# Pre-norm transformer block: linear attention and top-2 expert feed-forward

A Trainium2 kernel in raw Bass, and a series of changes to it. Each change is traced through the code, then its result is given.

The kernel first normalizes each of eight batches and projects it to q, k and v, with q and k split into high and low parts that the sync queue stacks for the feature matmuls. Then `batches` runs 16 units per batch: the tensor engine makes features in `feat_ps`, the scalar engine takes the exponential, the vector engine finishes the ELU, and the tail of the batch before (attention output, projection, second normalization) is woven into the same units. Last come the routing and the expert loop, which sums all eight gated experts into `qk_ps` for groups of 512 tokens. Each engine has one program, and counting semaphores order every buffer, including each PSUM bank shared by several users such as `ta_ps` and `qk_ps`.

## The reference

~~~python
import numpy as np
import jax
import jax.numpy as jnp
def _softmax(x, axis=-1):
    return jax.nn.softmax(x, axis=axis)
def _gelu(x):
    return jax.nn.gelu(x, approximate=True)
def _silu(x):
    return jax.nn.silu(x)
def _sigmoid(x):
    return jax.nn.sigmoid(x)
def _layernorm(x, axis=-1, eps=1e-05):
    m = jnp.mean(x, axis=axis, keepdims=True)
    v = jnp.var(x, axis=axis, keepdims=True)
    return (x - m) / jnp.sqrt(v + eps)
def _scatter_add(tgt, idx, src, axis=0):
    return tgt.at[idx].add(src)
def _segment_sum(src, seg, n):
    return jax.ops.segment_sum(src, seg, n)
kernel_name = 'mk_seq_preln_d1_jaxref_r8_72a439'
def setup_inputs(seed: int=0):
    np.random.seed(seed)
    _w = jnp.asarray
    def _L0_attn_setup():
        import jax, jax.numpy as jnp
        import numpy as np
        B, N, D = (4, 512, 128)
        H, F = (16, 128)
        HD = D // H
        key = jax.random.key(seed)
        k1, k2, k3, k4, k5 = jax.random.split(key, 5)
        x = jax.random.normal(k1, (B, N, D), dtype=jnp.float32)
        W_qkv = jax.random.normal(k2, (3 * D, D), dtype=jnp.float32) * np.sqrt(2.0 / D)
        proj = jax.random.normal(k3, (H, HD, F), dtype=jnp.float32) / np.sqrt(HD)
        W_out = jax.random.normal(k4, (D, D), dtype=jnp.float32) * np.sqrt(2.0 / D)
        b_out = jnp.zeros((D,), dtype=jnp.float32)
        return {'x': x, 'W_qkv': W_qkv, 'proj': proj, 'W_out': W_out, 'b_out': b_out}
    _L0_attn_in = _L0_attn_setup()
    def _L0_ffn_setup():
        import jax, jax.numpy as jnp
        import numpy as np
        EMBED_DIM = 128
        HIDDEN_DIM = 512
        NUM_EXPERTS = 8
        TOP_K = 2
        key = jax.random.key(seed)
        ks = jax.random.split(key, 4)
        std1 = float(np.sqrt(2.0 / EMBED_DIM))
        std2 = float(np.sqrt(2.0 / HIDDEN_DIM))
        x = jax.random.normal(ks[0], (1, 256, EMBED_DIM), dtype=jnp.float32)
        w_router = jax.random.normal(ks[1], (EMBED_DIM, NUM_EXPERTS), dtype=jnp.float32) * 0.02
        w1 = jax.random.normal(ks[2], (NUM_EXPERTS, EMBED_DIM, HIDDEN_DIM), dtype=jnp.float32) * std1
        b1 = jnp.zeros((NUM_EXPERTS, HIDDEN_DIM), dtype=jnp.float32)
        w2 = jax.random.normal(ks[3], (NUM_EXPERTS, HIDDEN_DIM, EMBED_DIM), dtype=jnp.float32) * std2
        b2 = jnp.zeros((NUM_EXPERTS, EMBED_DIM), dtype=jnp.float32)
        return {'x': x, 'w_router': w_router, 'w1': w1, 'b1': b1, 'w2': w2, 'b2': b2}
    _L0_ffn_in = _L0_ffn_setup()
    _d = {'L0_attn_x': _L0_attn_in['x'], 'L0_attn_W_qkv': _L0_attn_in['W_qkv'], 'L0_attn_proj': _L0_attn_in['proj'], 'L0_attn_W_out': _L0_attn_in['W_out'], 'L0_attn_b_out': _L0_attn_in['b_out'], 'L0_ffn_w_router': _L0_ffn_in['w_router'], 'L0_ffn_w1': _L0_ffn_in['w1'], 'L0_ffn_b1': _L0_ffn_in['b1'], 'L0_ffn_w2': _L0_ffn_in['w2'], 'L0_ffn_b2': _L0_ffn_in['b2']}
    _x0 = _d['L0_attn_x']
    _d['L0_attn_x'] = jax.random.normal(jax.random.fold_in(jax.random.key(seed), 1), (8, 256, 128), dtype=_x0.dtype)
    del _x0
    return _d
def reference(L0_attn_x, L0_attn_W_qkv, L0_attn_proj, L0_attn_W_out, L0_attn_b_out, L0_ffn_w_router, L0_ffn_w1, L0_ffn_b1, L0_ffn_w2, L0_ffn_b2):
    def _L0_attn_ref(x, W_qkv, proj, W_out, b_out):
        import jax, jax.numpy as jnp
        import numpy as np
        B, N, D = (4, 512, 128)
        H, F = (16, 128)
        HD = D // H
        b, n, d = x.shape
        qkv = x @ W_qkv.T
        q, k, v = jnp.split(qkv, 3, axis=-1)
        reshp = lambda t: t.reshape(b, n, H, HD).transpose(0, 2, 1, 3)
        q, k, v = (reshp(q), reshp(k), reshp(v))
        q_p = jax.nn.elu(jnp.einsum('bhnd,hdf->bhnf', q, proj)) + 1.0
        k_p = jax.nn.elu(jnp.einsum('bhnd,hdf->bhnf', k, proj)) + 1.0
        kv = jnp.einsum('bhnf,bhnd->bhfd', k_p, v)
        attn = jnp.einsum('bhnf,bhfd->bhnd', q_p, kv)
        k_sum = k_p.sum(axis=2)
        z = 1.0 / (jnp.einsum('bhnf,bhf->bhn', q_p, k_sum) + 1e-08)
        attn = attn * z[..., None]
        attn = attn.transpose(0, 2, 1, 3).reshape(b, n, d)
        return attn @ W_out.T + b_out
    def _L0_ffn_ref(x, w_router, w1, b1, w2, b2):
        import jax, jax.numpy as jnp
        import numpy as np
        EMBED_DIM = 128
        HIDDEN_DIM = 512
        NUM_EXPERTS = 8
        TOP_K = 2
        orig_shape = x.shape
        xf = x.reshape(-1, EMBED_DIM)
        logits = xf @ w_router
        probs = jax.nn.softmax(logits, axis=-1)
        topk_w, topk_idx = jax.lax.top_k(probs, TOP_K)
        mask = jax.nn.one_hot(topk_idx, NUM_EXPERTS, dtype=xf.dtype)
        weights = jnp.sum(topk_w[..., None] * mask, axis=1)
        h = jnp.einsum('te,ieh->tih', xf, w1) + b1
        h = jax.nn.gelu(h)
        out = jnp.einsum('tih,ihe->tie', h, w2) + b2
        out = jnp.sum(out * weights[..., None], axis=1)
        return out.reshape(orig_shape)
    x = L0_attn_x
    x = x + _L0_attn_ref(_layernorm(x, axis=-1), L0_attn_W_qkv, L0_attn_proj, L0_attn_W_out, L0_attn_b_out)
    x = x + _L0_ffn_ref(_layernorm(x, axis=-1), L0_ffn_w_router, L0_ffn_w1, L0_ffn_b1, L0_ffn_w2, L0_ffn_b2)
    return x
_drawn_inputs = setup_inputs
def setup_inputs(seed=0):
    import zlib
    import numpy as np
    out = dict(_drawn_inputs(seed))
    spreads = {'L0_attn_b_out': (0.0, 0.1), 'L0_ffn_b1': (0.0, 0.377), 'L0_ffn_b2': (0.0, 0.378)}
    factors = {}
    for name, (base, spread) in spreads.items():
        noise = np.random.default_rng([zlib.crc32(name.encode()), seed]).standard_normal(out[name].shape)
        drawn = base * np.exp(spread * noise) if base else spread * noise
        out[name] = jnp.asarray(drawn.astype(out[name].dtype))
    for name, factor in factors.items():
        out[name] = (out[name] * factor).astype(out[name].dtype)
    return out
~~~

## The kernel

This version passes the check below.

~~~python
from contextlib import ExitStack
import concourse.bass as bass
from concourse import mybir
F32 = mybir.dt.float32
F32R = mybir.dt.float32r
U32 = mybir.dt.uint32
ALU = mybir.AluOpType
ACT = mybir.ActivationFunctionType
AX = mybir.AxisListType
P = 128
D = 128
B, N = 8, 256
T = B * N // P
TPB = N // P
H, HD, F = 16, 8, 128
G = 4
HG = H // G
KS = 97
U = 16
RING = 4
FR = 8
VW = HD + 1
E, HID = 8, 512
C = HID // P
GT = 512
NG = T * P // GT
EPS = 1e-5
def build(nc, x, wqkvT, proj3, woT, bout, wr, w1, b1, w2, b2, ident, expert_no, pick, out):
    with ExitStack() as ctx:
        def sb(name, shape, dt=F32):
            return ctx.enter_context(nc.sbuf_tensor(name, shape, dt))
        def ps(name, shape):
            return ctx.enter_context(nc.psum_tensor(name, shape, F32))
        def sem(name):
            return ctx.enter_context(nc.semaphore(name))
        ident_s = sb("ident_s", [P, P])
        wqkvT_s = sb("wqkvT_s", [D, 3 * D])
        woT_s = sb("woT_s", [D, D])
        bout_s = sb("bout_s", [1, D])
        ones_row = sb("ones_row", [1, P])
        proj_raw = sb("proj_raw", [96, H * F])
        proj_st = sb("proj_st", [KS, H * F], F32R)
        wr_s = sb("wr_s", [D, E])
        w1_s = sb("w1_s", [D, E, HID])
        w2_s = sb("w2_s", [P, E, C, D])
        b1_s = sb("b1_s", [P, E, C])
        b2_s = sb("b2_s", [E, D])
        expert_no_s = sb("expert_no_s", [P, E])
        pick_s = sb("pick_s", [E, E, P])
        half_neg = sb("half_neg", [P, 2])
        x_all = sb("x_all", [P, T, D])
        xn = sb("xn", [P, 2, TPB, D])
        stats = sb("stats", [P, 2, TPB, 6])
        mv = sb("mv", [P, 2, TPB, 2])
        rstd = sb("rstd", [P, 2, TPB])
        xnT = sb("xnT", [D, 2, N])
        qk_hi = sb("qk_hi", [D, 2, T * P], F32R)
        qk_lo = sb("qk_lo", [D, 2, T * P], F32R)
        v_ext = sb("v_ext", [P, T, H, VW])
        stack = sb("stack", [KS, 2, G, 2, N], F32R)
        exps = sb("exps", [P, RING, 512])
        feats = sb("feats", [P, FR, 512])
        kv = sb("kv", [F, 2, H * VW])
        rden = sb("rden", [P, TPB * H])
        attn = sb("attn", [P, TPB, D])
        attnT = sb("attnT", [D, N])
        x1 = sb("x1", [P, T, D])
        xn2 = sb("xn2", [P, TPB, D])
        xn2T = sb("xn2T", [D, T * P])
        lmax = sb("lmax", [P, T])
        lexp = sb("lexp", [P, T, E])
        lsum = sb("lsum", [P, T])
        probs = sb("probs", [P, T, E])
        top8 = sb("top8", [P, T, 8])
        topi = sb("topi", [P, T, 8], U32)
        topf = sb("topf", [P, T, 2])
        chosen = sb("chosen", [P, 2, T, E])
        gate = sb("gate", [P, T, E])
        gateT = sb("gateT", [E, T * P])
        gel = sb("gel", [P, 4, GT])
        gs = sb("gs", [P, 4, GT])
        yT = sb("yT", [D, GT])
        res = sb("res", [P, GT // P, D])
        feat_ps = ps("feat_ps", [P, RING, 512])
        ta_ps = ps("ta_ps", [P, 2, 256])
        qk_ps = ps("qk_ps", [P, 512])
        kv_ps = ps("kv_ps", [P, 512])
        at_ps = ps("at_ps", [P, 512])
        kv_p = kv_ps[:, 0:H * VW]
        y_p = qk_ps[:, 0:TPB * D]
        consts_in = sem("consts_in")
        projw_in = sem("projw_in")
        ffw_in = sem("ffw_in")
        x_in = sem("x_in")
        set_up = sem("set_up")
        proj_split = sem("proj_split")
        ln_stats = sem("ln_stats")
        ln_mv = sem("ln_mv")
        ln_veps = sem("ln_veps")
        ln_rstd = sem("ln_rstd")
        ln_xn = sem("ln_xn")
        xnT_ps = sem("xnT_ps")
        xnT_sb = sem("xnT_sb")
        qk_mm = sem("qk_mm")
        v_mm = sem("v_mm")
        hi_done = sem("hi_done")
        lo_done = sem("lo_done")
        v_done = sem("v_done")
        stack_in = [sem("stack_in_even"), sem("stack_in_odd")]
        feat_mm = sem("feat_mm")
        exp_done = sem("exp_done")
        feat_done = sem("feat_done")
        feat_used = sem("feat_used")
        kv_sb = sem("kv_sb")
        den_done = sem("den_done")
        rden_done = sem("rden_done")
        attn_done = sem("attn_done")
        attnT_ps = sem("attnT_ps")
        attnT_sb = sem("attnT_sb")
        y_mm = sem("y_mm")
        x1_done = sem("x1_done")
        l2_stats = sem("l2_stats")
        l2_mv = sem("l2_mv")
        l2_veps = sem("l2_veps")
        l2_rstd = sem("l2_rstd")
        l2_xn = sem("l2_xn")
        xn2T_ps = sem("xn2T_ps")
        xn2T_sb = sem("xn2T_sb")
        logit_mm = sem("logit_mm")
        route = sem("route")
        lexp_done = sem("lexp_done")
        gateT_ps = sem("gateT_ps")
        gateT_sb = sem("gateT_sb")
        hid_mm = sem("hid_mm")
        gelu_done = sem("gelu_done")
        wb_mm = sem("wb_mm")
        gs_done = sem("gs_done")
        ex_mm = sem("ex_mm")
        yT_sb = sem("yT_sb")
        back_ps = sem("back_ps")
        res_done = sem("res_done")
        stored = sem("stored")
        dve_met, pool_met, sp_met = sem("dve_met"), sem("pool_met"), sem("sp_met")
        lg_all = qk_ps[:, 0:T * E].rearrange("p (t e) -> p t e", e=E)
        block = ctx.enter_context(nc.Block())
        @block.sync
        def _(sp):
            xt = x.rearrange("(t p) d -> p t d", p=P)
            sp.dma_start(x_all[:, 0:4, :], xt[:, 0:4, :]).then_inc(x_in, 16)
            sp.dma_start(ident_s[:], ident).then_inc(consts_in, 16)
            sp.dma_start(wqkvT_s[:], wqkvT).then_inc(consts_in, 16)
            sp.dma_start(woT_s[:], woT).then_inc(consts_in, 16)
            sp.dma_start(bout_s[:], bout).then_inc(consts_in, 16)
            sp.dma_start(proj_raw[:], proj3).then_inc(projw_in, 16)
            sp.dma_start(x_all[:, 4:T, :], xt[:, 4:T, :]).then_inc(x_in, 16)
            sp.dma_start(wr_s[:], wr).then_inc(consts_in, 16)
            sp.dma_start(expert_no_s[:], expert_no).then_inc(consts_in, 16)
            sp.dma_start(pick_s[:], pick).then_inc(consts_in, 16)
            sp.dma_start(w1_s[:], w1.rearrange("e d h -> d e h")).then_inc(ffw_in, 16)
            sp.dma_start(w2_s[:], w2.rearrange("e (c p) d -> p e c d", p=P)).then_inc(ffw_in, 16)
            sp.dma_start(b1_s[:], b1).then_inc(ffw_in, 16)
            sp.dma_start(b2_s[:], b2).then_inc(ffw_in, 16)
            hi_v = qk_hi[:].bitcast(F32).rearrange("p s (b n) -> p s b n", n=N)
            lo_v = qk_lo[:].bitcast(F32).rearrange("p s (b n) -> p s b n", n=N)
            st = stack[:].bitcast(F32)
            def stack_batch(b, k):
                for g in range(G):
                    rows = slice(32 * g, 32 * g + 32)
                    for at, src in ((0, hi_v), (32, lo_v), (64, hi_v)):
                        sp.dma_start(st[at:at + 32, k, g, :, :], src[rows, :, b, :]).then_inc(stack_in[k], 16)
            for b in range(2):
                sp.wait_ge(hi_done, b + 1)
                sp.wait_ge(lo_done, b + 1)
                stack_batch(b, b)
            with sp.Fori(1, B // 2) as i:
                for k in range(2):
                    sp.wait_ge(feat_mm, i * (2 * U) + (k - 1) * U)
                    sp.sem_inc(sp_met)
                    sp.wait_ge(hi_done, i * 2 + (k + 1))
                    sp.sem_inc(sp_met)
                    sp.wait_ge(lo_done, i * 2 + (k + 1))
                    sp.sem_inc(sp_met)
                    hv = qk_hi[:].bitcast(F32).rearrange("p s (i k n) -> p s i k n", n=N, k=2)
                    lv = qk_lo[:].bitcast(F32).rearrange("p s (i k n) -> p s i k n", n=N, k=2)
                    for g in range(G):
                        rows = slice(32 * g, 32 * g + 32)
                        for at, src in ((0, hv), (32, lv), (64, hv)):
                            sp.dma_start(st[at:at + 32, k, g, :, :], src[rows, :, i, k, :]).then_inc(stack_in[k], 16)
            ot = out.rearrange("(g t p) d -> g p t d", p=P, t=GT // P)
            for g in range(NG):
                sp.wait_ge(res_done, g + 1)
                sp.dma_start(ot[g], res[:]).then_inc(stored, 16)
                sp.wait_ge(stored, 16 * (g + 1))
        @block.gpsimd
        def _(pool):
            pool.memset(ones_row[:], 1.0).then_inc(set_up, 1)
            pool.memset(half_neg[:], -0.5).then_inc(set_up, 1)
            pool.memset(v_ext[:, :, :, HD:VW], 1.0).then_inc(set_up, 1)
            pool.wait_ge(set_up, 5)
            def rstd_of(b, k, m_sem, v_sem, r_sem):
                pool.wait_ge(m_sem, b * 2 + 2)
                pool.sem_inc(pool_met)
                pool.tensor_scalar(rstd[:, k, :], mv[:, k, :, 1], EPS, None, ALU.add).then_inc(v_sem, 1)
                pool.wait_ge(v_sem, b + 1)
                pool.tensor_tensor(rstd[:, k, :], rstd[:, k, :], half_neg[:], ALU.pow).then_inc(r_sem, 1)
            with pool.Fori(0, B // 2) as i:
                for k in range(2):
                    rstd_of(i * 2 + k, k, ln_mv, ln_veps, ln_rstd)
            with pool.Fori(0, B // 2) as i:
                for k in range(2):
                    rstd_of(i * 2 + k, k, l2_mv, l2_veps, l2_rstd)
        def is_first(b):
            return isinstance(b, int) and b == 0
        def pairs(eng, body):
            body(0, 0, 0)
            body(1, 0, 1)
            with eng.Fori(1, B // 2) as i:
                body(i * 2, i, 0)
                body(i * 2 + 1, i, 1)
        def batches(eng, body):
            body(0, 0, 0, True, False)
            with eng.Fori(0, B // 2 - 1) as i:
                body(i * 2 + 1, 1, i, True, True)
                body(i * 2 + 2, 0, i + 1, True, True)
            body(B - 1, 1, B // 2 - 1, True, True)
            body(B, 0, B // 2, False, True)
        x_v = x_all[:].rearrange("p (i k) d -> p i (k d)", k=2)
        x1_v = x1[:].rearrange("p (i k) d -> p i (k d)", k=2)
        xn2T_v = xn2T[:].rearrange("p (b n) -> p b n", n=N)
        def at(view, b):
            return view[:, b, :]
        @block.vector
        def _(dve):
            dve.memset(stack[96:97, :, :, :, :].bitcast(F32), 1.0).then_inc(set_up, 1)
            dve.memset(proj_st[96:97, :].bitcast(F32), 1.0).then_inc(set_up, 1)
            dve.wait_ge(projw_in, 16)
            dve.tensor_copy(proj_st[0:96, :], proj_raw[:]).then_inc(proj_split, 1)
            dve.wait_ge(proj_split, 1)
            dve.tensor_tensor(proj_st[64:96, :], proj_raw[64:96, :], proj_st[64:96, :].bitcast(F32),
                              ALU.subtract).then_inc(proj_split, 1)
            xs = x_all[:].rearrange("p (i k j) d -> p i k j d", k=2, j=TPB)
            hi_s = qk_hi[:].rearrange("p s (i k n) -> p s i k n", k=2, n=N)
            lo_s = qk_lo[:].rearrange("p s (i k n) -> p s i k n", k=2, n=N)
            def lo_part(b, i, k):
                dve.wait_ge(hi_done, b + 1)
                dve.tensor_tensor(lo_s[:, :, i, k, :], qk_ps[:].rearrange("p (s n) -> p s n", s=2),
                                  hi_s[:, :, i, k, :].bitcast(F32), ALU.subtract).then_inc(lo_done, 1)
            dve.wait_ge(x_in, 32)
            def norm(b, i, k):
                for j in range(TPB):
                    dve.bn_stats(stats[:, k, j, :], xs[:, i, k, j, :]).then_inc(ln_stats, 1)
                for j in range(TPB):
                    dve.wait_ge(ln_stats, b * 2 + (j + 1))
                    dve.sem_inc(dve_met)
                    dve.bn_aggr(mv[:, k, j, :], stats[:, k, j, :]).then_inc(ln_mv, 1)
                dve.wait_ge(ln_rstd, b + 1)
                if not is_first(b):
                    dve.wait_ge(xnT_ps, b)
                for j in range(TPB):
                    dve.tensor_scalar(xn[:, k, j, :], xs[:, i, k, j, :], mv[:, k, j, 0:1], rstd[:, k, j:j + 1],
                                      ALU.subtract, ALU.mult).then_inc(ln_xn, 1)
                lo_part(b, i, k)
            pairs(dve, norm)
            def body(b, k, r, units, tail):
                for u in range(U if units else 0):
                    dve.wait_ge(exp_done, b * U + (u + 1))
                    if not (isinstance(b, int) and b * U + u < FR):
                        dve.wait_ge(feat_used, b * U + (u + 1 - FR))
                    dve.scalar_tensor_tensor(out=feats[:, u % FR, :], in0=exps[:, u % RING, :], scalar=1.0,
                                             in1=feat_ps[:, u % RING, :], op0=ALU.min, op1=ALU.max
                                             ).then_inc(feat_done, 1)
                    if tail:
                        piece(b, k, u)
                if not units:
                    for u in range(U):
                        piece(b, k, u)
            def piece(b, k, u):
                kp = 1 - k
                ap = at_ps[:, 0:TPB * H * VW].rearrange("p (t v) -> p t v", v=VW)
                if u == 5:
                    dve.wait_ge(feat_used, b * U)
                    dve.tensor_scalar(rden[:], ap[:, :, HD], 1e-8, None, ALU.add).then_inc(den_done, 1)
                    dve.wait_ge(den_done, b)
                    dve.reciprocal(rden[:], rden[:]).then_inc(rden_done, 1)
                    dve.wait_ge(rden_done, b)
                    dve.tensor_tensor(attn[:].rearrange("p j (h d) -> p (j h) d", d=HD), ap[:, :, 0:HD],
                                      rden[:].rearrange("p (t o) -> p t o", o=1).to_broadcast((P, TPB * H, HD)),
                                      ALU.mult).then_inc(attn_done, 1)
                if u == 9:
                    dve.wait_ge(y_mm, b)
                    dve.tensor_tensor(at(x1_v, b - 1), y_p, at(x_v, b - 1), ALU.add).then_inc(x1_done, 1)
                    dve.wait_ge(x1_done, b)
                    dve.sem_inc(dve_met)
                    xv = at(x1_v, b - 1).rearrange("p (j d) -> p j d", j=TPB)
                    for j in range(TPB):
                        dve.bn_stats(stats[:, k, j, :], xv[:, j, :]).then_inc(l2_stats, 1)
                if u == 10:
                    for j in range(TPB):
                        dve.wait_ge(l2_stats, b * 2 + (j - 1))
                        dve.sem_inc(dve_met)
                        dve.bn_aggr(mv[:, kp, j, :], stats[:, k, j, :]).then_inc(l2_mv, 1)
                if u == 12:
                    dve.wait_ge(l2_rstd, b)
                    xv = at(x1_v, b - 1).rearrange("p (j d) -> p j d", j=TPB)
                    for j in range(TPB):
                        dve.tensor_scalar(xn2[:, j, :], xv[:, j, :], mv[:, kp, j, 0:1], rstd[:, kp, j:j + 1],
                                          ALU.subtract, ALU.mult).then_inc(l2_xn, 1)
            batches(dve, body)
            dve.wait_ge(logit_mm, T)
            step = 0
            def link(ins):
                nonlocal step
                step += 1
                ins.then_inc(route, 1)
                dve.wait_ge(route, step)
            link(dve.tensor_reduce(lmax[:], lg_all, AX.X, ALU.max))
            bc = lambda t: t.rearrange("p (t o) -> p t o", o=1).to_broadcast((P, T, E))
            link(dve.tensor_tensor(lexp[:], lg_all, bc(lmax[:]), ALU.subtract))
            dve.wait_ge(lexp_done, 1)
            link(dve.tensor_reduce(lsum[:], lexp[:], AX.X, ALU.add))
            link(dve.reciprocal(lsum[:], lsum[:]))
            link(dve.tensor_tensor(probs[:], lexp[:], bc(lsum[:]), ALU.mult))
            for t in range(T):
                ins = dve.max(top8[:, t, :], probs[:, t, :])
            link(ins)
            for t in range(T):
                ins = dve.max_index(topi[:, t, :], top8[:, t, :], probs[:, t, :])
            link(ins)
            link(dve.tensor_copy(topf[:], topi[:, :, 0:2]))
            en = expert_no_s[:].rearrange("p (o e) -> p o e", o=1).to_broadcast((P, T, E))
            for r in range(2):
                link(dve.tensor_tensor(chosen[:, r, :, :], en,
                                       topf[:, :, r:r + 1].to_broadcast((P, T, E)), ALU.is_equal))
            link(dve.tensor_tensor(chosen[:, 0, :, :], chosen[:, 0, :, :], chosen[:, 1, :, :], ALU.add))
            link(dve.tensor_tensor(gate[:], probs[:], chosen[:, 0, :, :], ALU.mult))
            dve.wait_ge(ffw_in, 64)
            for g in range(NG):
                n = g * E
                for e in range(E):
                    for c in range(C):
                        m = (n + e) * C + c
                        dve.wait_ge(gelu_done, m + 1)
                        dve.wait_ge(wb_mm, n + e + 1)
                        if m >= 4:
                            dve.wait_ge(ex_mm, m - 3)
                        dve.tensor_tensor(gs[:, c, :], gel[:, c, :], at_ps[:], ALU.mult).then_inc(gs_done, 1)
                dve.wait_ge(back_ps, g + 1)
                if g:
                    dve.wait_ge(stored, 16 * g)
                dve.tensor_tensor(res[:].rearrange("p t d -> p (t d)"), kv_ps[:],
                                  x1[:, 4 * g:4 * g + 4, :].rearrange("p t d -> p (t d)"),
                                  ALU.add).then_inc(res_done, 1)
        @block.scalar
        def _(act):
            hi_s = qk_hi[:].rearrange("p s (i k n) -> p s i k n", k=2, n=N)
            v_s = v_ext[:].rearrange("p (i k j) h v -> p i k (j h) v", k=2, j=TPB)
            with act.Fori(0, B // 2) as i:
                for k in range(2):
                    b = i * 2 + k
                    act.wait_ge(xnT_ps, b + 1)
                    act.copy(xnT[:, k, :], ta_ps[:, 0, :]).then_inc(xnT_sb, 1)
                    act.wait_ge(qk_mm, b + 1)
                    act.copy(hi_s[:, :, i, k, :], qk_ps[:].rearrange("p (s n) -> p s n", s=2)).then_inc(hi_done, 1)
                    act.wait_ge(v_mm, b + 1)
                    act.copy(v_s[:, i, k, :, 0:HD],
                             ta_ps[:, 0, :].rearrange("p (t d) -> p t d", d=HD)).then_inc(v_done, 1)
            def body(b, k, r, units, tail):
                for u in range(U if units else 0):
                    if u == 12:
                        act.wait_ge(feat_used, b * U + 8)
                        act.copy(kv[:, k, :], kv_p).then_inc(kv_sb, 1)
                    act.wait_ge(feat_mm, b * U + (u + 1))
                    act.activation(exps[:, u % RING, :], feat_ps[:, u % RING, :], ACT.Exp,
                                   bias=-1.0).then_inc(exp_done, 1)
                    if tail:
                        piece(b, k, u)
                if not units:
                    for u in range(U):
                        piece(b, k, u)
            def piece(b, k, u):
                if u == 9:
                    act.wait_ge(attnT_ps, b)
                    act.copy(attnT[:], ta_ps[:, 1, :]).then_inc(attnT_sb, 1)
                if u == 15:
                    act.wait_ge(xn2T_ps, b)
                    act.copy(at(xn2T_v, b - 1), ta_ps[:, 1, :]).then_inc(xn2T_sb, 1)
            batches(act, body)
            act.wait_ge(route, 2)
            act.activation(lexp[:], lexp[:], ACT.Exp).then_inc(lexp_done, 1)
            act.wait_ge(ffw_in, 64)
            for g in range(NG):
                act.wait_ge(gateT_ps, g + 1)
                act.copy(gateT[:, g * GT:(g + 1) * GT], ta_ps[0:E, :, :].rearrange("p a n -> p (a n)")
                         ).then_inc(gateT_sb, 1)
            for g in range(NG):
                for e in range(E):
                    for c in range(C):
                        m = (g * E + e) * C + c
                        act.wait_ge(hid_mm, m + 1)
                        if m >= 4:
                            act.wait_ge(gs_done, m - 3)
                        act.activation(gel[:, c, :], feat_ps[:, c, :], ACT.Gelu_apprx_tanh,
                                       bias=b1_s[:, e, c:c + 1]).then_inc(gelu_done, 1)
                act.wait_ge(ex_mm, (g + 1) * E * C)
                act.copy(yT[:], qk_ps[:]).then_inc(yT_sb, 1)
        @block.tensor
        def _(pe):
            pe.wait_ge(consts_in, 16 * 7)
            pe.wait_ge(set_up, 5)
            def project(b, i, k):
                pe.wait_ge(ln_xn, b * 2 + 2)
                if not is_first(b):
                    pe.wait_ge(v_done, b)
                for j in range(TPB):
                    mm = pe.transpose(ta_ps[:, 0, j * P:(j + 1) * P], xn[:, k, j, :], ident_s[:])
                mm.then_inc(xnT_ps, 1)
                pe.wait_ge(xnT_sb, b + 1)
                if not is_first(b):
                    pe.wait_ge(lo_done, b)
                for s in range(2):
                    mm = pe.matmul(qk_ps[:, s * N:(s + 1) * N], wqkvT_s[:, s * D:(s + 1) * D], xnT[:, k, :],
                                   start=True, stop=True)
                mm.then_inc(qk_mm, 1)
                for j in range(TPB):
                    mm = pe.matmul(ta_ps[:, 0, j * P:(j + 1) * P], xnT[:, k, j * P:(j + 1) * P],
                                   wqkvT_s[:, 2 * D:3 * D], start=True, stop=True)
                mm.then_inc(v_mm, 1)
            pairs(pe, project)
            pe.wait_ge(proj_split, 2)
            v_t = v_ext[:].rearrange("p (b j) h v -> p b (j h v)", j=TPB)
            def feature(b, k, u):
                slot = u % RING
                if u < 8:
                    g, j = u // 2, u % 2
                    mm = pe.matmul(feat_ps[:, slot, :], stack[:, k, g, 1, j * P:(j + 1) * P],
                                   proj_st[:, g * 512:(g + 1) * 512], start=True, stop=True)
                else:
                    for h in (2 * (u - 8), 2 * (u - 8) + 1):
                        mm = pe.matmul(feat_ps[:, slot, (h % 2) * N:(h % 2 + 1) * N],
                                       proj_st[:, h * F:(h + 1) * F], stack[:, k, h // HG, 0, :],
                                       start=True, stop=True)
                mm.then_inc(feat_mm, 1)
            def kv_group(b, k, g):
                for h in range(HG * g, HG * g + HG):
                    for j in range(TPB):
                        f = feats[:, (2 * g + j) % FR, (h % HG) * F:(h % HG + 1) * F]
                        v0 = (j * H + h) * VW
                        mm = pe.matmul(kv_ps[:, h * VW:(h + 1) * VW], f, v_t[:, b, v0:v0 + VW],
                                       start=(j == 0), stop=(j == TPB - 1))
                mm.then_inc(feat_used, 2)
            def attn_unit(k, m):
                for h in (2 * m, 2 * m + 1):
                    for j in range(TPB):
                        f = feats[:, (8 + m) % FR, (h % 2) * N + j * P:(h % 2) * N + (j + 1) * P]
                        o = (j * H + h) * VW
                        mm = pe.matmul(at_ps[:, o:o + VW], f, kv[:, k, h * VW:(h + 1) * VW], start=True, stop=True)
                mm.then_inc(feat_used, 1)
            def body(b, k, r, units, tail):
                if units:
                    pe.wait_ge(stack_in[k], r * (12 * 16) + 12 * 16)
                for u in range(U):
                    if units:
                        if not (isinstance(b, int) and b * U + u < RING):
                            pe.wait_ge(feat_done, b * U + (u + 1 - RING))
                        feature(b, k, u)
                        if u in (5, 7, 9, 11):
                            g = (u - 5) // 2
                            pe.wait_ge(feat_done, b * U + (2 * g + 2))
                            kv_group(b, k, g)
                        if u >= 12:
                            if u == 12:
                                pe.wait_ge(kv_sb, b + 1)
                                if not (isinstance(b, int) and b == 0):
                                    pe.wait_ge(attn_done, b)
                            pe.wait_ge(feat_done, b * U + (u - 3))
                            attn_unit(k, u - 12)
                    if tail and u < 4:
                        pe.wait_ge(feat_done, b * U + (u - 3))
                        attn_unit(1 - k, u + 4)
                    if tail and u == 8:
                        pe.wait_ge(attn_done, b)
                        if not units:
                            pe.wait_ge(xn2T_sb, b - 1)
                        for j in range(TPB):
                            mm = pe.transpose(ta_ps[:, 1, j * P:(j + 1) * P], attn[:, j, :], ident_s[:])
                        mm.then_inc(attnT_ps, 1)
                    if tail and u == 11:
                        pe.wait_ge(attnT_sb, b)
                        for j in range(TPB):
                            yo = qk_ps[:, j * D:(j + 1) * D]
                            pe.matmul(yo, attnT[:, j * P:(j + 1) * P], woT_s[:], start=True, stop=False)
                            mm = pe.matmul(yo, ones_row[:], bout_s[:], start=False, stop=True)
                        mm.then_inc(y_mm, 1)
                    if tail and u == 15:
                        pe.wait_ge(l2_xn, b * 2)
                        for j in range(TPB):
                            mm = pe.transpose(ta_ps[:, 1, j * P:(j + 1) * P], xn2[:, j, :], ident_s[:])
                        mm.then_inc(xn2T_ps, 1)
            batches(pe, body)
            pe.wait_ge(xn2T_sb, B)
            for t in range(T):
                mm = pe.matmul(qk_ps[:, t * E:(t + 1) * E], xn2T[:, t * P:(t + 1) * P], wr_s[:], start=True, stop=True)
                mm.then_inc(logit_mm, 1)
            pe.wait_ge(route, 12)
            for g in range(NG):
                if g:
                    pe.wait_ge(gateT_sb, g)
                for t in range(4):
                    mm = pe.transpose(ta_ps[0:E, t // 2, (t % 2) * P:(t % 2 + 1) * P], gate[:, 4 * g + t, :], ident_s[:])
                mm.then_inc(gateT_ps, 1)
            pe.wait_ge(gateT_sb, NG)
            pe.wait_ge(ffw_in, 64)
            def up(m):
                g, e, c = m // (E * C), m // C % E, m % C
                if m >= 4:
                    pe.wait_ge(gelu_done, m - 3)
                pe.matmul(feat_ps[:, c, :], w1_s[:, e, c * P:(c + 1) * P], xn2T[:, g * GT:(g + 1) * GT],
                          start=True, stop=True).then_inc(hid_mm, 1)
            def down(m):
                g, e, c = m // (E * C), m // C % E, m % C
                if m % (E * C) == 0:
                    if g:
                        pe.wait_ge(yT_sb, g)
                    pe.matmul(qk_ps[:], b2_s[:], gateT[:, g * GT:(g + 1) * GT], start=True, stop=False)
                if c == 0:
                    if m:
                        pe.wait_ge(gs_done, m)
                    pe.matmul(at_ps[:], pick_s[:, e, :], gateT[:, g * GT:(g + 1) * GT], start=True,
                              stop=True).then_inc(wb_mm, 1)
                pe.wait_ge(gs_done, m + 1)
                pe.matmul(qk_ps[:], w2_s[:, e, c, :], gs[:, c, :], start=False,
                          stop=(m % (E * C) == E * C - 1)).then_inc(ex_mm, 1)
            M = NG * E * C
            for m in range(M + 4):
                if m < M:
                    up(m)
                if m >= 4:
                    down(m - 4)
                    if (m - 3) % (E * C) == 0:
                        g = (m - 3) // (E * C) - 1
                        pe.wait_ge(yT_sb, g + 1)
                        if g:
                            pe.wait_ge(res_done, g)
                        for t in range(4):
                            mm = pe.transpose(kv_ps[:, t * P:(t + 1) * P], yT[:, t * P:(t + 1) * P], ident_s[:])
                        mm.then_inc(back_ps, 1)
_OUT = (B, N, D)
def kernel(L0_attn_x, L0_attn_W_qkv, L0_attn_proj, L0_attn_W_out, L0_attn_b_out, L0_ffn_w_router,
           L0_ffn_w1, L0_ffn_b1, L0_ffn_w2, L0_ffn_b2):
    import numpy as np
    import concourse.bacc as bacc
    from concourse.bass_utils import run_bass_kernel_spmd
    proj = np.asarray(L0_attn_proj)
    proj3 = np.zeros((3, HG, HD, G, HG, F), proj.dtype)
    for j in range(HG):
        proj3[:, j, :, :, j, :] = proj.reshape(G, HG, HD, F)[:, j].transpose(1, 0, 2)
    pick = np.zeros((E, E, P), np.float32)
    for e in range(E):
        pick[e, e, :] = 1.0
    arrays = {
        "x": np.asarray(L0_attn_x).reshape(T * P, D),
        "wqkvT": np.asarray(L0_attn_W_qkv).T,
        "proj3": proj3.reshape(96, H * F),
        "woT": np.asarray(L0_attn_W_out).T,
        "bout": np.asarray(L0_attn_b_out).reshape(1, D),
        "wr": np.asarray(L0_ffn_w_router),
        "w1": np.asarray(L0_ffn_w1),
        "b1": np.asarray(L0_ffn_b1).reshape(E, C, P).transpose(2, 0, 1),
        "w2": np.asarray(L0_ffn_w2),
        "b2": np.asarray(L0_ffn_b2),
        "ident": np.eye(P, dtype=np.float32),
        "expert_no": np.tile(np.arange(E, dtype=np.float32), (P, 1)),
        "pick": pick,
    }
    arrays = {k: np.ascontiguousarray(v) for k, v in arrays.items()}
    nc = bacc.Bacc("TRN2", target_bir_lowering=False, num_devices=1)
    args = [nc.dram_tensor(k, v.shape, mybir.dt.from_np(v.dtype), kind="ExternalInput").ap() for k, v in arrays.items()]
    out = nc.dram_tensor("out", (T * P, D), F32, kind="ExternalOutput").ap()
    build(nc, *args, out)
    r = run_bass_kernel_spmd(nc, [arrays], core_ids=[0])
    return r.results[0]["out"].reshape(B, N, D)
~~~

## The check

Each version is built for the chip and then run in the instruction-level simulator with its race detector on. The run must end, and the outputs must be finite and agree with the reference within bounds. A version can fail by a data race (a PSUM bank conflict among them), a semaphore race, a deadlock, NaN or inf, wrong values, a read of memory that it has not written, or a refusal by the build. The simulator fills memory that was never written with NaN and refuses most reads of bytes that still belong to an earlier tile.

## Change 1, to the kernel above

~~~diff
--- before.py
+++ after.py
@@ -407,25 +407,24 @@
         def _(pe):
             pe.wait_ge(consts_in, 16 * 7)
             pe.wait_ge(set_up, 5)
-            def project(b, i, k):
-                pe.wait_ge(ln_xn, b * 2 + 2)
-                if not is_first(b):
+            with pe.Fori(0, B // 2) as i:
+                for k in range(2):
+                    b = i * 2 + k
+                    pe.wait_ge(ln_xn, b * 2 + 2)
                     pe.wait_ge(v_done, b)
-                for j in range(TPB):
-                    mm = pe.transpose(ta_ps[:, 0, j * P:(j + 1) * P], xn[:, k, j, :], ident_s[:])
-                mm.then_inc(xnT_ps, 1)
-                pe.wait_ge(xnT_sb, b + 1)
-                if not is_first(b):
+                    for j in range(TPB):
+                        mm = pe.transpose(ta_ps[:, 0, j * P:(j + 1) * P], xn[:, k, j, :], ident_s[:])
+                    mm.then_inc(xnT_ps, 1)
+                    pe.wait_ge(xnT_sb, b + 1)
                     pe.wait_ge(lo_done, b)
-                for s in range(2):
-                    mm = pe.matmul(qk_ps[:, s * N:(s + 1) * N], wqkvT_s[:, s * D:(s + 1) * D], xnT[:, k, :],
-                                   start=True, stop=True)
-                mm.then_inc(qk_mm, 1)
-                for j in range(TPB):
-                    mm = pe.matmul(ta_ps[:, 0, j * P:(j + 1) * P], xnT[:, k, j * P:(j + 1) * P],
-                                   wqkvT_s[:, 2 * D:3 * D], start=True, stop=True)
-                mm.then_inc(v_mm, 1)
-            pairs(pe, project)
+                    for s in range(2):
+                        mm = pe.matmul(qk_ps[:, s * N:(s + 1) * N], wqkvT_s[:, s * D:(s + 1) * D], xnT[:, k, :],
+                                       start=True, stop=True)
+                    mm.then_inc(qk_mm, 1)
+                    for j in range(TPB):
+                        mm = pe.matmul(ta_ps[:, 0, j * P:(j + 1) * P], xnT[:, k, j * P:(j + 1) * P],
+                                       wqkvT_s[:, 2 * D:3 * D], start=True, stop=True)
+                    mm.then_inc(v_mm, 1)
             pe.wait_ge(proj_split, 2)
             v_t = v_ext[:].rearrange("p (b j) h v -> p b (j h v)", j=TPB)
             def feature(b, k, u):
~~~

The tensor engine's unrolled first two batches and the `project` function become one `Fori` over all batch pairs, with the waits on `v_done` and `lo_done` now issued for every batch. Two things are to be checked: whether the waits on `v_done` and `lo_done` let batch 0 through, and whether each later batch overwrites `ta_ps` and `qk_ps` only after their readers have finished.

On the first trip `i` and `k` are 0, so `b = i * 2 + k` is 0 and the waits ask for `v_done` and `lo_done` at 0. A count of 0 already meets them, so batch 0 needs neither producer. Later, the scalar copy into `v_s` and the subtraction in `lo_part` each add 1 per batch. A target of b therefore needs only batches 0 to b − 1, whose tensor work was issued earlier, so no wait looks ahead.

`ta_ps[:, 0]` is read twice per batch. The copy into `xnT` raises `xnT_sb` to b + 1, which the tensor engine awaits before it writes the v product there. The copy into `v_s` raises `v_done`, awaited before the next transposes. `qk_ps` is read by the scalar copy that raises `hi_done`, then by `lo_part`, which waits for `hi_done` at b + 1 before it reads and raises `lo_done`. `lo_done` at b thus covers both reads of batch b − 1, and every overwrite follows its readers.

Verdict: it passes the check.

Result: the version passed the check.

## Change 2, on top of change 1

~~~diff
--- before.py
+++ after.py
@@ -209,14 +209,6 @@
             with pool.Fori(0, B // 2) as i:
                 for k in range(2):
                     rstd_of(i * 2 + k, k, l2_mv, l2_veps, l2_rstd)
-        def is_first(b):
-            return isinstance(b, int) and b == 0
-        def pairs(eng, body):
-            body(0, 0, 0)
-            body(1, 0, 1)
-            with eng.Fori(1, B // 2) as i:
-                body(i * 2, i, 0)
-                body(i * 2 + 1, i, 1)
         def batches(eng, body):
             body(0, 0, 0, True, False)
             with eng.Fori(0, B // 2 - 1) as i:
@@ -246,21 +238,21 @@
                 dve.tensor_tensor(lo_s[:, :, i, k, :], qk_ps[:].rearrange("p (s n) -> p s n", s=2),
                                   hi_s[:, :, i, k, :].bitcast(F32), ALU.subtract).then_inc(lo_done, 1)
             dve.wait_ge(x_in, 32)
-            def norm(b, i, k):
-                for j in range(TPB):
-                    dve.bn_stats(stats[:, k, j, :], xs[:, i, k, j, :]).then_inc(ln_stats, 1)
-                for j in range(TPB):
-                    dve.wait_ge(ln_stats, b * 2 + (j + 1))
-                    dve.sem_inc(dve_met)
-                    dve.bn_aggr(mv[:, k, j, :], stats[:, k, j, :]).then_inc(ln_mv, 1)
-                dve.wait_ge(ln_rstd, b + 1)
-                if not is_first(b):
+            with dve.Fori(0, B // 2) as i:
+                for k in range(2):
+                    b = i * 2 + k
+                    for j in range(TPB):
+                        dve.bn_stats(stats[:, k, j, :], xs[:, i, k, j, :]).then_inc(ln_stats, 1)
+                    for j in range(TPB):
+                        dve.wait_ge(ln_stats, b * 2 + (j + 1))
+                        dve.sem_inc(dve_met)
+                        dve.bn_aggr(mv[:, k, j, :], stats[:, k, j, :]).then_inc(ln_mv, 1)
+                    dve.wait_ge(ln_rstd, b + 1)
                     dve.wait_ge(xnT_ps, b)
-                for j in range(TPB):
-                    dve.tensor_scalar(xn[:, k, j, :], xs[:, i, k, j, :], mv[:, k, j, 0:1], rstd[:, k, j:j + 1],
-                                      ALU.subtract, ALU.mult).then_inc(ln_xn, 1)
-                lo_part(b, i, k)
-            pairs(dve, norm)
+                    for j in range(TPB):
+                        dve.tensor_scalar(xn[:, k, j, :], xs[:, i, k, j, :], mv[:, k, j, 0:1], rstd[:, k, j:j + 1],
+                                          ALU.subtract, ALU.mult).then_inc(ln_xn, 1)
+                    lo_part(b, i, k)
             def body(b, k, r, units, tail):
                 for u in range(U if units else 0):
                     dve.wait_ge(exp_done, b * U + (u + 1))
~~~

The vector engine's `norm` becomes one `Fori` over all batch pairs, waiting on `xnT_ps` for every batch, and the helpers `is_first` and `pairs` are deleted. Two things are to be checked: whether the wait on `xnT_ps` admits batch 0 and still protects `xn[:, k]` from being overwritten before its transpose, and whether no remaining code calls `is_first` or `pairs`.

`dve.wait_ge(xnT_ps, b)` asks for 0 in batch 0, which an untouched semaphore meets. `xnT_ps` rises once per batch, on the second of two transposes, and matmuls complete in program order by the Trainium skill's page "TensorE: Matmul & The Clock Gate". `xn` has two slots, and batch b writes slot b mod 2, last read by the transposes of batch b − 2. A count of b means that batches up to b − 1 are transposed, so the slot is free. The count is reachable: the transposes of batch b − 1 wait for `ln_xn` at 2b, raised by the vector engine one body earlier, and for `v_done` at b − 1, which comes from batch b − 2.

In the version it starts from, the tensor engine's projection is already a plain `pe.Fori(0, B // 2)`. The only remaining uses were `pairs(dve, norm)` and the `is_first` test inside `norm`, and both go. `batches` calls only its `body`, and the bodies spell out `isinstance(b, int)` themselves, so no name is left undefined.

Verdict: it passes the check.

Result: the version passed the check.

## Change 3, to the kernel above

~~~diff
--- before.py
+++ after.py
@@ -246,21 +246,21 @@
                 dve.tensor_tensor(lo_s[:, :, i, k, :], qk_ps[:].rearrange("p (s n) -> p s n", s=2),
                                   hi_s[:, :, i, k, :].bitcast(F32), ALU.subtract).then_inc(lo_done, 1)
             dve.wait_ge(x_in, 32)
-            def norm(b, i, k):
-                for j in range(TPB):
-                    dve.bn_stats(stats[:, k, j, :], xs[:, i, k, j, :]).then_inc(ln_stats, 1)
-                for j in range(TPB):
-                    dve.wait_ge(ln_stats, b * 2 + (j + 1))
-                    dve.sem_inc(dve_met)
-                    dve.bn_aggr(mv[:, k, j, :], stats[:, k, j, :]).then_inc(ln_mv, 1)
-                dve.wait_ge(ln_rstd, b + 1)
-                if not is_first(b):
+            with dve.Fori(0, B // 2) as i:
+                for k in range(2):
+                    b = i * 2 + k
+                    for j in range(TPB):
+                        dve.bn_stats(stats[:, k, j, :], xs[:, i, k, j, :]).then_inc(ln_stats, 1)
+                    for j in range(TPB):
+                        dve.wait_ge(ln_stats, b * 2 + (j + 1))
+                        dve.sem_inc(dve_met)
+                        dve.bn_aggr(mv[:, k, j, :], stats[:, k, j, :]).then_inc(ln_mv, 1)
+                    dve.wait_ge(ln_rstd, b + 1)
                     dve.wait_ge(xnT_ps, b)
-                for j in range(TPB):
-                    dve.tensor_scalar(xn[:, k, j, :], xs[:, i, k, j, :], mv[:, k, j, 0:1], rstd[:, k, j:j + 1],
-                                      ALU.subtract, ALU.mult).then_inc(ln_xn, 1)
-                lo_part(b, i, k)
-            pairs(dve, norm)
+                    for j in range(TPB):
+                        dve.tensor_scalar(xn[:, k, j, :], xs[:, i, k, j, :], mv[:, k, j, 0:1], rstd[:, k, j:j + 1],
+                                          ALU.subtract, ALU.mult).then_inc(ln_xn, 1)
+                    lo_part(b, i, k)
             def body(b, k, r, units, tail):
                 for u in range(U if units else 0):
                     dve.wait_ge(exp_done, b * U + (u + 1))
~~~

The vector engine's `norm` is rolled into one `Fori` over all batch pairs with an unconditional wait on `xnT_ps`, while the tensor engine keeps `pairs(pe, project)`. Two things are to be checked: whether the rolled loop's counts on `ln_stats`, `ln_rstd` and `xnT_ps` match their producers from batch 0 on, and whether `stats`, `mv` and `xn` are rewritten only after their previous readers finish.

Each batch makes two `bn_stats`, each adding 1 to `ln_stats`, and the waits ask for 2b + 1 and 2b + 2. The gpsimd loop waits for `ln_mv` at 2b + 2, the two `bn_aggr`, and adds 1 to `ln_rstd`, awaited at b + 1. `pairs(pe, project)` calls `project` for batches 0 to 7 in order, one `xnT_ps` each, awaited at b. For batch 0 the targets are 1, 2, 1 and 0, each met by work already issued.

All three buffers have two slots chosen by `k`. The slot of `stats` is read by `bn_aggr`, which has finished once `ln_rstd` stands at b + 1. `mv` is also read by the gpsimd add, which precedes that increment, and by the two `tensor_scalar`, which raise `ln_xn` to 2b + 2. The tensor engine awaits that count before `qk_mm`, `hi_done` follows `qk_mm`, and `lo_part` awaits `hi_done`, so the trip ends with those reads done. `xn` is rewritten with `xnT_ps` at b, which includes the transposes of batch b − 2.

Verdict: it passes the check.

Result: the version passed the check.

## Change 4, on top of change 2

~~~diff
--- before.py
+++ after.py
@@ -84,10 +84,10 @@
         feat_ps = ps("feat_ps", [P, RING, 512])
         ta_ps = ps("ta_ps", [P, 2, 256])
         qk_ps = ps("qk_ps", [P, 512])
-        kv_ps = ps("kv_ps", [P, 512])
+        kvy_ps = ps("kvy_ps", [P, 512])
         at_ps = ps("at_ps", [P, 512])
-        kv_p = kv_ps[:, 0:H * VW]
-        y_p = qk_ps[:, 0:TPB * D]
+        kv_p = kvy_ps[:, 0:H * VW]
+        y_p = kvy_ps[:, 144:400]
         consts_in = sem("consts_in")
         projw_in = sem("projw_in")
         ffw_in = sem("ffw_in")
@@ -339,7 +339,7 @@
                 dve.wait_ge(back_ps, g + 1)
                 if g:
                     dve.wait_ge(stored, 16 * g)
-                dve.tensor_tensor(res[:].rearrange("p t d -> p (t d)"), kv_ps[:],
+                dve.tensor_tensor(res[:].rearrange("p t d -> p (t d)"), kvy_ps[:],
                                   x1[:, 4 * g:4 * g + 4, :].rearrange("p t d -> p (t d)"),
                                   ALU.add).then_inc(res_done, 1)
         @block.scalar
@@ -436,7 +436,7 @@
                     for j in range(TPB):
                         f = feats[:, (2 * g + j) % FR, (h % HG) * F:(h % HG + 1) * F]
                         v0 = (j * H + h) * VW
-                        mm = pe.matmul(kv_ps[:, h * VW:(h + 1) * VW], f, v_t[:, b, v0:v0 + VW],
+                        mm = pe.matmul(kvy_ps[:, h * VW:(h + 1) * VW], f, v_t[:, b, v0:v0 + VW],
                                        start=(j == 0), stop=(j == TPB - 1))
                 mm.then_inc(feat_used, 2)
             def attn_unit(k, m):
@@ -470,7 +470,7 @@
                         attn_unit(1 - k, u + 4)
                     if tail and u == 8:
                         pe.wait_ge(attn_done, b)
-                        if not units:
+                        if not (isinstance(b, int) and b == 1):
                             pe.wait_ge(xn2T_sb, b - 1)
                         for j in range(TPB):
                             mm = pe.transpose(ta_ps[:, 1, j * P:(j + 1) * P], attn[:, j, :], ident_s[:])
@@ -478,7 +478,7 @@
                     if tail and u == 11:
                         pe.wait_ge(attnT_sb, b)
                         for j in range(TPB):
-                            yo = qk_ps[:, j * D:(j + 1) * D]
+                            yo = kvy_ps[:, 144 + j * D:144 + (j + 1) * D]
                             pe.matmul(yo, attnT[:, j * P:(j + 1) * P], woT_s[:], start=True, stop=False)
                             mm = pe.matmul(yo, ones_row[:], bout_s[:], start=False, stop=True)
                         mm.then_inc(y_mm, 1)
@@ -520,7 +520,7 @@
                               stop=True).then_inc(wb_mm, 1)
                 pe.wait_ge(gs_done, m + 1)
                 pe.matmul(qk_ps[:], w2_s[:, e, c, :], gs[:, c, :], start=False,
-                          stop=(m % (E * C) == E * C - 1)).then_inc(ex_mm, 1)
+                          stop=(m % (E * C) == E * C - 1), skip_group_check=True).then_inc(ex_mm, 1)
             M = NG * E * C
             for m in range(M + 4):
                 if m < M:
@@ -533,7 +533,7 @@
                         if g:
                             pe.wait_ge(res_done, g)
                         for t in range(4):
-                            mm = pe.transpose(kv_ps[:, t * P:(t + 1) * P], yT[:, t * P:(t + 1) * P], ident_s[:])
+                            mm = pe.transpose(kvy_ps[:, t * P:(t + 1) * P], yT[:, t * P:(t + 1) * P], ident_s[:])
                         mm.then_inc(back_ps, 1)
 _OUT = (B, N, D)
 def kernel(L0_attn_x, L0_attn_W_qkv, L0_attn_proj, L0_attn_W_out, L0_attn_b_out, L0_ffn_w_router,
~~~

`kv_ps` becomes `kvy_ps`, `y_p` moves from `qk_ps` to its columns 144 to 400, the `xn2T_sb` wait covers more tail bodies, and `down` gains `skip_group_check=True`. Two things are to be checked: whether tensor writes to `y_p` are ordered against the scalar copy of `kv_p` in that bank, and whether `start=True` on `yo` never interrupts an unfinished `kv_group` sum.

`kv_p` is columns 0 to 144 of `kvy_ps` and `y_p` columns 144 to 400; 512 fp32 columns are 2048 bytes, one bank. In the first tail body, b = 1, the tensor engine at `u == 11` issues `kv_group` for g = 3, whose last matmul lifts `feat_used` to 16 + 8 = 24. Behind it come four matmuls into `yo`. The scalar engine's `act.wait_ge(feat_used, b * U + 8)` asks for 24 and then copies `kv_p`. `attnT_sb`, awaited before `yo`, was raised at scalar unit 9, and `y_mm` is awaited only by the vector engine. Nothing orders the `yo` writes against the copy. The Trainium skill's page "PSUM — Partial Sum Buffer" makes that a collision even on disjoint columns, with wrong data read.

`start=True` on `yo` clears the bank's written bits, but all four `kv_group` sums precede it in tensor order, so none is cut. `skip_group_check=True` also leaves the `qk_ps` group open for `act.copy(yT[:], qk_ps[:])`, but that read follows every attention body, so the bank collision comes first.

Verdict: it fails with a data race.

Result: the version failed with a data race.

~~~text
PsumBankConflict: PSUM bank conflict (core 0): Activation READ(kvy_ps) and the earlier PE WRITE(kvy_ps) both use PSUM bank 6, partitions 0-31, and nothing orders them: the earlier instruction is PE instruction #189 and engine Activation is only synchronized with PE instructions through #186. Two engines may not access one 2048-byte PSUM bank within the same 32-partition quadrant at the same time, reads included and whether or not their bytes overlap (here partitions 0-127 on PE and 0-127 on Activation): the bank is one single-ported RAM per partition and the hardware does not arbitrate. On trn2 the NEFF runs to completion and NRT reports TRAINIUM_NC_ERROR_TYPE_PSUM_COLLISION (NRT_EXEC_COMPLETED_WITH_ERR, code 1004), a colliding read can return corrupted data and a colliding Activation or DVE write is mostly dropped; measured for every pairing of a PE write, an Activation read or write and a DVE read or write in one block, clean across quadrants and across banks. Order the two with a semaphore wait, or put them on different banks. (neuron-cc's scheduler fences such pairs, in a pass concourse does not run; Tile serializes the accesses to each PSUM bank.)
[cut]
~~~
